# A change to a kernel

A Trainium2 kernel in Tile. Each change is traced through the code before it is run; then its result is given, and at the end why.

## The reference

~~~python
import numpy as np
import jax
import jax.numpy as jnp
def _softmax(x, axis=-1):
    return jax.nn.softmax(x, axis=axis)
def _gelu(x):
    return jax.nn.gelu(x, approximate=True)
def _silu(x):
    return jax.nn.silu(x)
def _sigmoid(x):
    return jax.nn.sigmoid(x)
def _layernorm(x, axis=-1, eps=1e-05):
    m = jnp.mean(x, axis=axis, keepdims=True)
    v = jnp.var(x, axis=axis, keepdims=True)
    return (x - m) / jnp.sqrt(v + eps)
def _scatter_add(tgt, idx, src, axis=0):
    return tgt.at[idx].add(src)
def _segment_sum(src, seg, n):
    return jax.ops.segment_sum(src, seg, n)
kernel_name = 'mk_xattn_seq_d1_seqx_r4_64a91f'
def setup_inputs(seed: int=0):
    np.random.seed(seed)
    _w = jnp.asarray
    def _rec_inputs():
        import jax
        import jax.numpy as jnp
        _rk = jax.random.key(seed)
        x = -0.000719 + 1.001 * jax.random.normal(jax.random.fold_in(_rk, 1), (16, 112, 320), jnp.float32)
        _lenS = 112 - jax.random.randint(jax.random.fold_in(_rk, 7), (16,), 0, max(1, 112 // 4) + 1, jnp.int32)
        _lenS2 = 375 - jax.random.randint(jax.random.fold_in(_rk, 8), (16,), 0, max(1, 375 // 4) + 1, jnp.int32)
        _ctx_2048P = jax.random.normal(jax.random.fold_in(_rk, 11), (16, 16, 512), jnp.float32)
        _ctx_2048c = jax.random.dirichlet(jax.random.fold_in(_rk, 511), 0.3 * jnp.ones((16,), jnp.float32), (16, 375))
        _ctx_2048t = jnp.einsum('bsk,bkd->bsd', _ctx_2048c, _ctx_2048P)
        _ctx_2048t = _ctx_2048t * jax.lax.rsqrt(jnp.mean(jnp.square(_ctx_2048t)) + 1e-12) * 0.953939
        ctx_2048 = 0.00257118 + 0.99863 * (_ctx_2048t + 0.3 * jax.random.normal(jax.random.fold_in(_rk, 611), (16, 375, 512), jnp.float32))
        fside_S_0 = jax.random.uniform(jax.random.fold_in(_rk, 12), (112,), jnp.float32, 0.0, 0.999706)
        return (x, ctx_2048, fside_S_0)
    x, ctx_2048, fside_S_0 = _rec_inputs()
    def _L0_xattn_setup():
        import jax, jax.numpy as jnp
        import numpy as np
        HEADS = 20
        NUM_TOKENS = 4
        IP_SCALE = 1.0
        SEM_SCALE = 0.5
        RESCALE = 1.0
        EPS = 1e-12
        def _l2norm(x, axis=-1):
            n = jnp.sqrt(jnp.sum(x * x, axis=axis, keepdims=True))
            return x / jnp.maximum(n, EPS)
        key = jax.random.key(seed)
        ks = jax.random.split(key, 10)
        B, S, C = (2, 256, 320)
        T, E = (81, 512)
        inp = {'hidden_states': jax.random.normal(ks[0], (B, S, C), jnp.float32), 'encoder_hidden_states': jax.random.normal(ks[1], (B, T, E), jnp.float32), 'spatial_mask': jax.random.uniform(ks[2], (S,), jnp.float32), 'W_q': jax.random.normal(ks[3], (C, C), jnp.float32) * C ** (-0.5), 'W_k': jax.random.normal(ks[4], (E, C), jnp.float32) * E ** (-0.5), 'W_v': jax.random.normal(ks[5], (E, C), jnp.float32) * E ** (-0.5), 'W_k_ip': jax.random.normal(ks[6], (E, C), jnp.float32) * E ** (-0.5), 'W_v_ip': jax.random.normal(ks[7], (E, C), jnp.float32) * E ** (-0.5), 'W_out': jax.random.normal(ks[8], (C, C), jnp.float32) * C ** (-0.5), 'b_out': jnp.zeros((C,), jnp.float32)}
        return inp
    _L0_xattn_all = _L0_xattn_setup()
    _L0_xattn_in = {k: v for k, v in _L0_xattn_all.items() if k in ('W_q', 'W_k', 'W_v', 'W_k_ip', 'W_v_ip', 'W_out', 'b_out')}
    del _L0_xattn_all
    return {'x': x, 'ctx_2048': ctx_2048, 'fside_S_0': fside_S_0, 'L0_xattn_W_q': _L0_xattn_in['W_q'], 'L0_xattn_W_k': _L0_xattn_in['W_k'], 'L0_xattn_W_v': _L0_xattn_in['W_v'], 'L0_xattn_W_k_ip': _L0_xattn_in['W_k_ip'], 'L0_xattn_W_v_ip': _L0_xattn_in['W_v_ip'], 'L0_xattn_W_out': _L0_xattn_in['W_out'], 'L0_xattn_b_out': _L0_xattn_in['b_out']}
def reference(x, ctx_2048, fside_S_0, L0_xattn_W_q, L0_xattn_W_k, L0_xattn_W_v, L0_xattn_W_k_ip, L0_xattn_W_v_ip, L0_xattn_W_out, L0_xattn_b_out):
    import jax
    import jax.numpy as jnp
    def _L0_xattn_ref(hidden_states, encoder_hidden_states, spatial_mask, W_q, W_k, W_v, W_k_ip, W_v_ip, W_out, b_out):
        import jax, jax.numpy as jnp
        import numpy as np
        HEADS = 20
        NUM_TOKENS = 4
        IP_SCALE = 1.0
        SEM_SCALE = 0.5
        RESCALE = 1.0
        EPS = 1e-12
        def _l2norm(x, axis=-1):
            n = jnp.sqrt(jnp.sum(x * x, axis=axis, keepdims=True))
            return x / jnp.maximum(n, EPS)
        B, S, C = hidden_states.shape
        H = HEADS
        Dh = C // H
        attn_scale = Dh ** (-0.5)
        residual = hidden_states
        text_ehs = encoder_hidden_states[:, :-NUM_TOKENS]
        ip_ehs = encoder_hidden_states[:, -NUM_TOKENS:]
        def heads(x):
            return x.reshape(B, -1, H, Dh).transpose(0, 2, 1, 3)
        q = heads(hidden_states @ W_q)
        k_t = heads(text_ehs @ W_k)
        v_t = heads(text_ehs @ W_v)
        scores_t = jnp.einsum('bhsd,bhtd->bhst', q, k_t) * attn_scale
        probs_t = jax.nn.softmax(scores_t, axis=-1)
        text_out = jnp.einsum('bhst,bhtd->bhsd', probs_t, v_t)
        text_out = text_out.transpose(0, 2, 1, 3).reshape(B, S, C)
        k_ip = heads(ip_ehs @ W_k_ip)
        v_ip = heads(ip_ehs @ W_v_ip)
        attn_scores = jnp.einsum('bhsd,bhnd->bhsn', q, k_ip) * attn_scale
        qsem = jnp.einsum('bhst,bte->bhse', probs_t, text_ehs)
        qsem = _l2norm(qsem)
        ip_n = _l2norm(ip_ehs)
        sem = jnp.einsum('bhse,bne->bhsn', qsem, ip_n)
        sem = jax.lax.stop_gradient(sem)
        fused = attn_scores + SEM_SCALE * sem
        probs_ip = jax.nn.softmax(fused, axis=-1)
        probs_ip = probs_ip * spatial_mask[None, None, :, None]
        ip_out = jnp.einsum('bhsn,bhnd->bhsd', probs_ip, v_ip)
        ip_out = ip_out.transpose(0, 2, 1, 3).reshape(B, S, C)
        out = text_out + IP_SCALE * ip_out
        out = out @ W_out + b_out
        out = out + residual
        return out / RESCALE
    x = _L0_xattn_ref(x, ctx_2048, fside_S_0, L0_xattn_W_q, L0_xattn_W_k, L0_xattn_W_v, L0_xattn_W_k_ip, L0_xattn_W_v_ip, L0_xattn_W_out, L0_xattn_b_out)
    return x
_drawn_inputs = setup_inputs
def setup_inputs(seed=0):
    import zlib
    import numpy as np
    out = dict(_drawn_inputs(seed))
    spreads = {'L0_xattn_b_out': (0.0, 0.1)}
    factors = {}
    for name, (base, spread) in spreads.items():
        noise = np.random.default_rng([zlib.crc32(name.encode()), seed]).standard_normal(out[name].shape)
        drawn = base * np.exp(spread * noise) if base else spread * noise
        out[name] = jnp.asarray(drawn.astype(out[name].dtype))
    for name, factor in factors.items():
        out[name] = (out[name] * factor).astype(out[name].dtype)
    return out
~~~

## The kernel

This version passes the check below.

~~~python
from contextlib import ExitStack
import concourse.bass as bass
import concourse.tile as tile
from concourse import mybir
from concourse.masks import make_identity
from concourse._compat import with_exitstack
F32 = mybir.dt.float32
F32R = mybir.dt.float32r
BF16 = mybir.dt.bfloat16
F16 = mybir.dt.float16
AF = mybir.ActivationFunctionType
ALU = mybir.AluOpType
AX = mybir.AxisListType
PSUM = bass.MemoryType.PSUM
S, C, E, H, DH = 112, 320, 512, 20, 16
TT, NI = 371, 4
TP = TT + 1
XW = NI + TP
EK = E // 128
HT = ((0, 0, 128, 0, 0, 8), (1, 0, 128, 64, 0, 8), (2, 0, 32, 0, 8, 2), (2, 32, 32, 64, 8, 2))
CK = ((0, 128), (1, 128), (2, 64))
T0 = (0, 116, 244)
TN = (116, 128, 127)
TE = (116, 244, 372)
US = 264
UO = DH + NI
UW = 2 * US + UO + TE[2]
MC = 4
NK = 2
MW = 72
LEAD = 11
STEP = 860.0
KR = 64
XO = C + KR
PW = TT
EPS = 1e-12
@with_exitstack
def xattn_kernel(ctx: ExitStack, tc: tile.TileContext, x, xT, cT, ipT, ipN, fs,
                 wq, wk, wvk, wki, wvi, wo, msk, one, out):
    nc = tc.nc
    NB = x.shape[0]
    NH = NB * H
    NTOK = ipN.shape[0]
    pe, act, dve, pool, sp = nc.tensor, nc.scalar, nc.vector, nc.gpsimd, nc.sync
    cp = ctx.enter_context(tc.tile_pool(name="cp", bufs=1))
    p1 = ctx.enter_context(tc.tile_pool(name="p1", bufs=1))
    p2 = ctx.enter_context(tc.tile_pool(name="p2", bufs=2))
    p3 = ctx.enter_context(tc.tile_pool(name="p3", bufs=3))
    dram = ctx.enter_context(tc.tile_pool(name="dram", bufs=1, space=bass.MemoryType.DRAM))
    psS = ctx.enter_context(tc.tile_pool(name="psS", bufs=2, space=PSUM))
    psT = ctx.enter_context(tc.tile_pool(name="psT", bufs=2, space=PSUM))
    psZ = ctx.enter_context(tc.tile_pool(name="psZ", bufs=2, space=PSUM))
    psM = psT
    psA = ctx.enter_context(tc.tile_pool(name="psA", bufs=2, space=PSUM))
    todo = {}
    now = [0]
    def at(delay, eng, fn):
        todo.setdefault((now[0] + delay, eng), []).append(fn)
    def run(eng):
        for fn in todo.pop((now[0], eng), []):
            fn()
    moves = []
    def restack(n=3):
        for _ in range(min(n, len(moves))):
            moves.pop(0)()
    def run_all():
        while todo:
            for eng in "avp":
                run(eng)
            restack(99)
            now[0] += 1
    class Chain:
        LAG = {"vv": 0, "va": 1, "vm": 2, "vp": 2, "av": 1, "am": 2, "aa": 0, "ma": 0, "mv": 0, "mm": 0,
               "pv": 2, "pp": 1, "pm": 1, "ap": 1, "mp": 1, "pa": 1, "vt": 1, "ta": 0}
        def __init__(self):
            self.ops, self.ready, self.last = [], 0, None
        def add(self, *ops):
            if not self.ops:
                self.last = None
            self.ops.extend(ops)
        def take(self, eng):
            if not self.ops or self.ops[0][0] != eng:
                return None
            if self.last and now[0] < self.last[1] + self.LAG[self.last[0] + eng]:
                return None
            op = self.ops.pop(0)
            op[1]()
            self.last = (eng, now[0])
            return op[2] if len(op) > 2 else 0
        def drain(self):
            while self.ops:
                self.ops.pop(0)[1]()
    mq, gq, dq = Chain(), Chain(), Chain()
    def trickle(n=1):
        for _ in range(n):
            for q in (mq, gq, dq):
                if q.take("v") is not None:
                    break
    banks = [(psA, "A"), (psZ, "Z"), (psS, "S"), (psT, "T")]
    def pA():
        banks.append(banks.pop(0))
        p, t = banks[-1]
        return p.tile([128, 512], F32, tag=t, name="pa")
    def pM():
        return psA.tile([128, 512], F32, tag="A", name="pm")
    pin = [False]
    def dma(q, dst, src):
        ins = q.dma_start(out=dst, in_=src)
        if pin[0]:
            tc.keep_in_program_order(ins)
    def pcopy(dst, src):
        pool.tensor_scalar(dst, src, 1.0, 1.0, ALU.mult, ALU.mult)
    def slot(u):
        return u[:, 0:3 * US].rearrange("p (k w) -> p k w", w=US)[:, :, 0:DH]
    ident = cp.tile([128, 128], F32, name="ident")
    make_identity(nc, ident)
    identh = cp.tile([128, 128], F16, name="identh")
    dve.tensor_copy(identh, ident)
    half = cp.tile([128, 5], F32, name="half")
    dve.memset(half, 0.5)
    KS = [cp.tile([128, H // 2, XW], F16, name=f"KS{i}") for i in range(NK)]
    QS = [cp.tile([128, H * S + 16], F16, name=f"QS{i}") for i in range(2)]
    QV = [t[:, 0:H * S].rearrange("p (h b s) -> p h b s", b=2, s=S) for t in QS]
    PL = [cp.tile([128, 3, 128], BF16, name=f"PL{i}") for i in range(4)]
    U = [[cp.tile([128, 2, UW], F32R, name=f"U{i}{j}") for j in range(2)] for i in range(2)]
    XX = [[cp.tile([128, EK, XO + XW], F32R, name=f"XX{i}{j}") for j in range(2)] for i in range(2)]
    PN = cp.tile([128, (LEAD + 2) * PW], F32, name="PN")
    Ub = [[cp.tile([128, UW], BF16, name=f"Ub{i}{j}") for j in range(2)] for i in range(2)]
    def ones(j):
        for p in (48, 112):
            dma(sp, KS[j][p:p + 3], one.rearrange("p (h t) -> p h t", t=XW))
    def fill_constants():
        for t in QS:
            dve.memset(t[:, H * S:], 0.0)
        for t in PL:
            dve.memset(t[:, :, S:128], 0.0)
        for i in range(2):
            dve.memset(U[i][0][:, :, UO + TE[0]:US].bitcast(F32), 0.0)
            dve.memset(Ub[i][0][:, UO + TE[0]:US], 0.0)
    def load(w, o, q=sp, k0=0, k1=9, buf=PN):
        rows, n = w.shape
        parts = []
        for k in range(k0, min(k1, -(-rows // 128)), 2):
            m = min(2, k1 - k, rows // 128 - k)
            raw = buf[:, o:o + max(m, 1) * n].rearrange("p (k c) -> p k c", c=n)
            o += 2 * n
            if m > 0:
                dma(q, raw[:, 0:m], w[128 * k:128 * (k + m)].rearrange("(k p) c -> p k c", p=128))
                parts.append((raw[:, 0:m], k, k + m, 128))
            else:
                r = rows - 128 * k
                dma(q, raw[0:r, 0], w[128 * k:rows])
                parts.append((raw[0:r, 0:1], k, k + 1, r))
        return parts
    def parts_of(parts, hi, lo, engs):
        for j, (raw, k0, k1, p) in enumerate(parts):
            e = engs[j]
            act.copy(hi[0:p, k0:k1], raw)
            e.tensor_tensor(lo[0:p, k0:k1], raw, hi[0:p, k0:k1].bitcast(F32), ALU.subtract)
    WQh, WQl = (cp.tile([128, 3, C], F32R, name=f"wq{j}") for j in range(2))
    WKh, WKl = (cp.tile([128, EK, 256], F32R, name=f"wk{j}") for j in range(2))
    WOh, WOl = (cp.tile([128, 3, C], F32R, name=f"wo{j}") for j in range(2))
    fst = cp.tile([S, 1], F32, name="fst")
    mskt = cp.tile([80, C], F16, name="mskt")
    iph = cp.tile([128, EK, NTOK], F32R, name="iph")
    ipl = cp.tile([128, EK, NTOK], F32R, name="ipl")
    kip = cp.tile([128, 2, 2, NTOK], F16, name="kip")
    kipr = cp.tile([128, NTOK], F16, name="kipr")
    vipd = dram.tile([NTOK, C], F32, name="vipd")
    def image_keys(ipTt, parts):
        for mt in range(3):
            ps = pA()
            n = 0
            for raw, k0, k1, _ in parts:
                for k in range(k0, k1):
                    pe.matmul(ps[:, 0:NTOK], raw[:, k - k0, 128 * mt:128 * mt + 128], ipTt[:, k], start=n == 0, stop=n == EK - 1)
                    n += 1
            if mt < 2:
                act.copy(kip[:, mt, 0], ps[:, 0:NTOK])
                dve.tensor_tensor(kip[:, mt, 1], ps[:, 0:NTOK], kip[:, mt, 0], ALU.subtract)
            else:
                act.copy(kipr, ps[:, 0:NTOK])
                dve.tensor_tensor(kipr[KR:128], ps[KR:128, 0:NTOK], kipr[KR:128], ALU.subtract)
    def image_norm(ipNt):
        ss = cp.tile([NTOK, 1], F32, name="ss")
        ipj = p2.tile([NTOK, E], F32, tag="V", name="ipj")
        dve.scalar_tensor_tensor(out=ipj, in0=ipNt, scalar=1.0, in1=ipNt, op0=ALU.mult, op1=ALU.mult, accum_out=ss)
        pool.tensor_tensor(ss, ss, half[0:NTOK, 0:1], ALU.pow)
        dve.tensor_scalar(ss, ss, EPS, None, ALU.max)
        dve.reciprocal(ss, ss)
        dve.tensor_scalar(ipj, ipNt, ss, None, ALU.mult)
        pt = pA()
        for k in range(EK):
            pe.transpose(pt[:, k * NTOK:(k + 1) * NTOK], ipj[:, k * 128:(k + 1) * 128], ident[0:NTOK, 0:NTOK])
        ptv = pt[:, 0:EK * NTOK].rearrange("p (k t) -> p k t", k=EK)
        act.copy(iph, ptv)
        dve.tensor_tensor(ipl, ptv, iph.bitcast(F32), ALU.subtract)
    def image_values(ipTt, parts):
        ps = pA()
        n = 0
        for raw, k0, k1, _ in parts:
            for k in range(k0, k1):
                ins = pe.matmul(ps[0:NTOK, 0:C], ipTt[:, k], raw[:, k - k0], start=n == 0, stop=n == EK - 1)
                if n == 0:
                    tc.keep_in_program_order(ins)
                n += 1
        vip = p1.tile([NTOK, C], F32, tag="xt", name="vip")
        act.copy(vip, ps[0:NTOK, 0:C])
        sp.dma_start(out=vipd, in_=vip)
    V, QP, RAW, XR, XS = {}, {}, {}, {}, {}
    NM, LS, IPS, ZT, QQ, RL, N2 = {}, {}, {}, {}, {}, {}, {}
    PF, PH, SP_, ZP, TPs = {}, {}, {}, {}, {}
    ready = set()
    seen = {"T": -1, "Z": -1, "K": -1, "R": -1, "U": -1, "M": -1}
    def fetch_ctx(b):
        for k in range(0, EK, 2):
            raw = p1.tile([128, 2, TP], F32, tag="craw", name="craw", bufs=2)
            dma(pool if b == 1 else sp, raw, cT[b, 128 * k:128 * k + 256].rearrange("(k p) t -> p k t", p=128))
            RAW[b, k], RAW[b, k + 1] = raw[:, 0], raw[:, 1]
    def fetch_x(g):
        w = min(2, NB - 2 * g) * S
        raw = p1.tile([128, 3, 2 * S], F32, tag="xr", name="xr")
        dma(sp, raw[:, :, 0:w], xT[:, 2 * g * S:2 * g * S + w].rearrange("(k p) t -> p k t", p=128))
        XR[g] = raw
    def qsplit(g):
        w = min(2, NB - 2 * g) * S
        raw = XR.pop(g)
        xh = p1.tile([128, 3, 2 * S], F32R, tag="xh", name="xh")
        xl = p1.tile([128, 3, 2 * S], F32R, tag="xl", name="xl")
        XS[g] = xh, xl
        for k0, k1, p in ((0, 2, 128), (2, 3, 64)):
            at(0, "a", lambda k0=k0, k1=k1, p=p: act.copy(xh[0:p, k0:k1, 0:w], raw[0:p, k0:k1, 0:w]))
            at(0, "v", lambda k0=k0, k1=k1, p=p: dve.tensor_tensor(
                xl[0:p, k0:k1, 0:w], raw[0:p, k0:k1, 0:w], xh[0:p, k0:k1, 0:w].bitcast(F32), ALU.subtract))
        at(0, "p", lambda: ready.add(("x", g)))
    open_ = [0]
    def close():
        open_[0] -= 1
    def qproj(g):
        w = min(2, NB - 2 * g) * S
        while ("x", g) not in ready:
            yield -1
        xh, xl = XS.pop(g)
        QP[g] = qp = p1.tile([128, 3, 2, 2 * S], F16, tag="qp", name="qp")
        for mt, m in CK:
            while open_[0] > 1:
                yield -1
            open_[0] += 1
            ps = pA()
            n = 0
            for k, p in CK:
                for a, b in ((WQh, xh), (WQl, xh), (WQh, xl)):
                    pe.matmul(ps[0:m, 0:w], a[0:p, k, 128 * mt:128 * mt + m], b[0:p, k, 0:w], start=n == 0, stop=n == 8)
                    n += 1
                    yield 105
            def evac(mt=mt, m=m, ps=ps):
                q1, q2 = (qp[0:m, mt, j, 0:w] for j in range(2))
                at(0, "a", lambda: act.activation(q1, ps[0:m, 0:w], AF.Copy, scale=0.25))
                at(0, "v", lambda: dve.scalar_tensor_tensor(out=q2, in0=ps[0:m, 0:w], scalar=0.25, in1=q1,
                                                            op0=ALU.mult, op1=ALU.subtract))
                at(0, "v", close)
            evac()
    def qstack(g):
        qp, w = QP[g], min(2, NB - 2 * g) * S
        assert seen["T"] >= H * (2 * g - 2) - 1
        for mt, p0, n, r0, h0, nh in HT:
            for r, c in enumerate((0, 0, 1)):
                moves.append(lambda mt=mt, p0=p0, n=n, r=r0 + 16 * r, c=c, h0=h0, nh=nh: sp.dma_start(
                    out=QS[g % 2][r:r + 16, 2 * S * h0:2 * S * (h0 + nh)].rearrange("p (h s) -> p h s", h=nh)[:, :, 0:w],
                    in_=qp[p0:p0 + n, mt, c, 0:w]))
    def split(b, k):
        Xh, Xl = (t[:, :, XO:XO + XW] for t in XX[b % 2])
        raw = RAW.pop((b, k))
        e, n = ((pool, "p") if k % 2 else (dve, "v"))
        at(0, "a", lambda: act.copy(Xh[:, k, NI:XW], raw))
        at(0, n, lambda: e.tensor_tensor(Xl[:, k, NI:XW], raw, Xh[:, k, NI:XW].bitcast(F32), ALU.subtract))
        if k == 0 and b > 0:
            image_columns(b)
        at(0, "p", lambda: ready.add((b, k)))
        if k == EK - 1 and b + 1 < NB:
            at(2, "p", lambda: fetch_ctx(b + 1))
    def image_columns(b):
        Xh, Xl = (t[:, :, XO:XO + XW] for t in XX[b % 2])
        at(0, "a", lambda: act.copy(Xh[:, :, 0:NI], iph[:, :, NI * b:NI * b + NI]))
        at(0, "v", lambda: dve.tensor_copy(Xl[:, :, 0:NI], ipl[:, :, NI * b:NI * b + NI].bitcast(F32)))
    def kvg(b):
        while seen["T"] < H * (b - NK + 1) - 1:
            yield -1
        XXh, XXl = XX[b % 2]
        Xh, Xl = (t[:, :, XO:XO + XW] for t in XX[b % 2])
        def stack(kps, mt, done):
            assert seen["T"] >= H * (b - NK + 1) - 1
            for mt_, p0, n, r0, h0, nh in HT:
                if mt_ != mt:
                    continue
                for r, c in ((0, 0), (2, 0), (1, 1)):
                    moves.append(lambda p0=p0, n=n, r=r0 + 16 * r, c=c, h0=h0, nh=nh: sp.dma_start(
                        out=KS[b % NK][r:r + 16, h0:h0 + nh, :], in_=kps[c][p0:p0 + n]))
            if done:
                moves.append(lambda: seen.update({done: b}))
        for mt in range(2):
            while open_[0] > 1:
                yield -1
            open_[0] += 1
            ps = pA()
            n = 0
            for k in range(EK):
                while (b, k) not in ready:
                    yield -1
                for a, x_ in ((WKh, Xh), (WKl, Xh), (WKh, Xl)):
                    pe.matmul(ps[:, 0:TP], a[:, k, 128 * mt:128 * mt + 128], x_[:, k, NI:XW], start=n == 0, stop=n == 11)
                    n += 1
                    yield 158
            def evac(mt=mt, ps=ps):
                kp = p2.tile([128, 2, XW], F16, tag="kp", name="kp")
                k1, k2 = (kp[:, j, NI:XW] for j in range(2))
                at(0, "a", lambda: act.copy(k1, ps[:, 0:TP]))
                at(0, "v", lambda: dve.tensor_tensor(k2, ps[:, 0:TP], k1, ALU.subtract))
                at(0, "v", close)
                at(0, "v", lambda: dve.tensor_copy(kp[:, :, 0:NI], kip[:, mt, :, NI * b:NI * b + NI]))
                at(0, "p", lambda: stack([kp[:, j] for j in range(2)], mt, "K" if mt else None))
            evac()
        yield 0
        while seen["Z"] < H * (b - 1) - 1:
            yield -1
        V[b] = Vt = p2.tile([128, 3, C], F32, tag="V", name="V")
        krt = p1.tile([128, 3, 2 * KR], F16, tag="krt", name="krt")
        u, ub = U[b % 2][0], Ub[b % 2][0]
        if b + 1 < NB:
            split(b + 1, 0)
        for t in range(3):
            if t == 1 and b % 2 and b + 1 < NB:
                qsplit((b + 1) // 2)
            if t == 2 and b % 2 and b + 1 < NB:
                yield from qproj((b + 1) // 2)
                at(1, "p", lambda: qstack((b + 1) // 2))
                if b + 3 < NB:
                    at(2, "p", lambda: fetch_x((b + 3) // 2))
            c0, w = NI + T0[t], NI + TE[t]
            for o, e in ((0, XO + w),) if t == 0 else ((XO, XO + w), (0, XO)):
                while open_[0] > 1:
                    yield -1
                open_[0] += 1
                ps = pA()
                n = 0
                for k in range(EK):
                    for a, x_ in ((Xh, XXh), (Xh, XXl), (Xl, XXh)):
                        pe.matmul(ps[:, 0:e - o], a[:, k, c0:c0 + 128], x_[:, k, o:e], start=n == 0, stop=n == 11)
                        n += 1
                        yield max((e - o) / 2.4, 107)
                def values(ps=ps):
                    kr = krt[:, t, 0:KR]
                    at(0, "a", lambda t=t: act.copy(Vt[:, t], ps[:, 0:C]))
                    at(0, "a", lambda: act.copy(kr, ps[:, C:XO]))
                    at(0, "v", lambda t=t: dve.tensor_tensor(krt[:, t, KR:2 * KR], ps[:, C:XO], kr, ALU.subtract))
                def gram(t=t, c0=c0, w=w, ps=ps[:, XO - o:e - o]):
                    s0 = US * t + DH
                    hi, lo = u[:, 0, s0:s0 + w], u[:, 1, s0:s0 + w]
                    for (d0, d1, sc) in ((0, c0, 1.0), (c0, w, 0.5)):
                        at(0, "a", lambda d0=d0, d1=d1, sc=sc: act.activation(hi[:, d0:d1], ps[:, d0:d1], AF.Copy, scale=sc))
                        at(0, "v", lambda d0=d0, d1=d1, sc=sc: dve.scalar_tensor_tensor(
                            out=lo[:, d0:d1], in0=ps[:, d0:d1], scalar=sc, in1=hi[:, d0:d1].bitcast(F32),
                            op0=ALU.mult, op1=ALU.subtract))
                    at(1, "p", lambda: pcopy(ub[:, s0:s0 + w], hi.bitcast(F32)))
                if o == 0:
                    values()
                if e > XO:
                    gram()
                at(0, "v", close)
            if b + 1 < NB:
                split(b + 1, t + 1)
        def last():
            slots_hi(H * b)
            slots_lo(H * b)
            pool.dma_start(out=U[b % 2][1], in_=u)
            sp.dma_start(out=Ub[b % 2][1], in_=ub)
            seen["U"] = b
        at(1, "p", last)
        at(0, "v", lambda: ready.add(("kr", b)))
        while ("kr", b) not in ready or open_[0] > 1:
            yield -1
        open_[0] += 1
        ps = psA.tile([128, 1024], F16, tag="A", name="pa")
        for t in range(3):
            pe.transpose(ps[:, T0[t]:TE[t]], krt[0:TE[t] - T0[t], t], identh[0:TE[t] - T0[t], 0:TE[t] - T0[t]])
            yield 55
        krp = p2.tile([128, 2, XW], F16, tag="kp", name="kp")[:, 0]
        at(0, "a", lambda: act.copy(krp[:, NI:XW], ps[:, 0:TP]))
        at(0, "v", close)
        at(0, "v", lambda: dve.tensor_copy(krp[:, 0:NI], kipr[:, NI * b:NI * b + NI]))
        at(0, "p", lambda: stack([krp[0:KR], krp[KR:128]], 2, "R"))
        yield 0
    def place(h):
        return 64 * (h % 2), h // 2
    joined, beside = [False], []
    M3 = [cp.tile([S, MW], F16, name=f"m3{i}") for i in range(2)]
    for t in M3:
        dve.memset(t, 0.0)
    def group(ins):
        if joined[0]:
            tc.keep_in_program_order(ins)
        joined[0] = True
    def scores_mm(i):
        b, h = divmod(i, H)
        SP_[i] = ps = psS.tile([128, 512], F32, tag="S", name="pss")
        r0, h2 = place(h)
        q0 = (2 * h2 + b % 2) * S
        group(pe.matmul(ps[:, 0:NI + TT], QS[b // 2 % 2][r0:r0 + 48, q0:q0 + 128], KS[b % NK][r0:r0 + 48, h2, 0:NI + TT],
                        start=True, stop=True))
    def scores_max(i):
        b, h = divmod(i, H)
        if h == 0:
            NM[b] = p3.tile([S, H], F32, tag="nm", name="nm")
            LS[b] = p3.tile([S, H], F32, tag="ls", name="ls")
        dve.tensor_reduce(NM[b][:, h:h + 1], SP_[i][0:S, NI:NI + TT], AX.X, ALU.max, negate=True)
        if h % MC == MC - 1:
            max_rows(i)
    def scores_ip(i):
        b, h = divmod(i, H)
        if h == 0:
            IPS[b] = p3.tile([S, H, NI], F32, tag="ips", name="ips")
        act.copy(IPS[b][:, h], SP_[i][0:S, 0:NI])
    def pn(i):
        o = i % (LEAD + 2) * PW
        return PN[0:S, o:o + TT]
    def scores_exp(i):
        b, h = divmod(i, H)
        act.activation(pn(i), SP_.pop(i)[0:S, NI:NI + TT], AF.Exp, bias=NM[b][:, h:h + 1],
                       accum_out=LS[b][:, h:h + 1])
    def max_rows(i):
        b, h = divmod(i, H)
        h0 = h - MC + 1
        nt = 2
        nmv = NM[b][:, h0:h0 + MC].rearrange("p (i t) -> p t i", t=nt)
        M3.append(M3.pop(0))
        m3 = M3[0]
        mv = m3[:, 0:3 * MC].rearrange("p (t j i) -> p t j i", t=nt, j=3)
        r = p2.tile([S, MC], F32, tag="mr", name="mr")
        rv = r.rearrange("p (t i) -> p t i", t=nt)
        mT = p2.tile([3 * MC, S], F16, tag="mT", name="mT")
        box = []
        def tr():
            t = TPs[beside[0]] if beside else psT.tile([128, 512], F32, tag="T", name="pt")
            box.append(t[:, 3 * S:512].bitcast(F16))
            group(pe.transpose(box[0][0:MW, 0:S], m3, identh[0:S, 0:S]))
        def ev():
            act.copy(mT, box[0][0:3 * MC, 0:S])
            n = MC // nt
            for t in range(nt):
                r0, h2 = place(h0 + t)
                sp.dma_start(out=QV[b // 2 % 2][r0 + 48:r0 + 51, h2:h2 + n, b % 2], in_=mT[3 * n * t:3 * n * (t + 1)])
            seen["M"] = i
        mq.add(("v", lambda: dve.tensor_copy(mv[:, :, 0], nmv)),
               ("v", lambda: dve.tensor_tensor(rv, nmv, mv[:, :, 0], ALU.subtract)),
               ("v", lambda: dve.tensor_copy(mv[:, :, 1], rv)),
               ("v", lambda: dve.tensor_tensor(mv[:, :, 2], rv, mv[:, :, 1], ALU.subtract)),
               ("t", tr), ("a", ev))
    def probs_mm(*hs):
        for i in hs:
            assert seen["M"] >= i
            seen["T"] = i
            TPs[i] = psT.tile([128, 512], F32, tag="T", name="pt")
        for k in range(3):
            for i in hs:
                b, h = divmod(i, H)
                r0, h2 = place(h)
                group(pe.matmul(TPs[i][:, k * S:(k + 1) * S], KS[b % NK][r0:r0 + 51, h2, NI + T0[k]:NI + T0[k] + 128],
                                QV[b // 2 % 2][r0:r0 + 51, h2, b % 2], start=True, stop=True))
        beside[:] = hs[-1:]
        mq.take("t")
        beside.clear()
    def probs_exp(i):
        PF[i] = pf = p2.tile([128, 3, S], F32, tag="pf", name="pf", bufs=3)
        act.activation(pf, TPs.pop(i)[:, 0:3 * S].rearrange("p (k s) -> p k s", k=3), AF.Exp)
    def probs_hi(i):
        ph = p2.tile([128, 3, S], F32R, tag="ph", name="ph", bufs=4)
        dve.tensor_copy(ph, PF[i])
        PH[i] = (ph, PL[i % 4])
    def probs_lo(i):
        ph, pl = PH[i]
        pool.tensor_tensor(pl[:, :, 0:S], PF.pop(i), ph.bitcast(F32), ALU.subtract)
    def slots_hi(i):
        b, h = divmod(i, H)
        u, ub = U[b % 2][i % 2], Ub[b % 2][i % 2]
        vs = V[b][:, :, DH * h:DH * h + DH]
        act.copy(slot(u[:, 0]), vs)
        act.copy(slot(ub), vs)
    def slots_lo(i):
        b, h = divmod(i, H)
        u = U[b % 2][i % 2]
        vs = V[b][:, :, DH * h:DH * h + DH]
        pool.tensor_tensor(slot(u[:, 1]), vs, slot(u[:, 0]).bitcast(F32), ALU.subtract)
    PLAN = (("l", 2), ("h0", 2), ("h0", 0), ("l", 1), ("h1", 2), ("h0", 1), ("h1", 1), ("h1", 0), ("l", 0))
    def mix_mm(i):
        b, h = divmod(i, H)
        ph, pl = PH.pop(i)
        seen["Z"] = i
        u, ub = U[b % 2][i % 2], Ub[b % 2][i % 2]
        ZP[i] = z = psZ.tile([128, 512], F32, tag="Z", name="pz")
        for n, (kind, k) in enumerate(PLAN):
            w, kk, c0 = UO + TE[k], TN[k], US * k
            st, sto = n == 0, n == len(PLAN) - 1
            if kind == "l":
                pe.matmul(z[:, 0:w], pl[0:kk, k], ub[0:kk, c0:c0 + w], start=st, stop=sto)
            else:
                pe.matmul(z[0:S, 0:w], ph[0:kk, k], u[0:kk, int(kind[1]), c0:c0 + w], start=st, stop=sto)
    def mix_out(i):
        b, h = divmod(i, H)
        if h == 0:
            QQ[b] = p2.tile([S, H], F32, tag="qq", name="qq")
        z = ZP.pop(i)
        jk = p1.tile([S, TT], BF16, tag="jk", name="jk")
        dve.scalar_tensor_tensor(out=jk, in0=z[0:S, UO:UO + TT], scalar=1.0, in1=pn(i),
                                 op0=ALU.mult, op1=ALU.mult, accum_out=QQ[b][:, h:h + 1])
        if h % 5 == 4:
            norm(b, h - 4)
    def mix_text(i):
        b, h = divmod(i, H)
        if h == 0:
            ZT[b] = p2.tile([S, H, UO], F32, tag="zt", name="zt")
        dve.tensor_copy(ZT[b][:, h], ZP[i][0:S, 0:UO])
    def norm(b, h0):
        if h0 == 0:
            RL[b] = p2.tile([S, H], F32, tag="rl", name="rl")
            N2[b] = p2.tile([S, H], F32, tag="n2", name="n2")
        hs = slice(h0, h0 + 5)
        rl, n2, ls, qq = RL[b][:, hs], N2[b][:, hs], LS[b][:, hs], QQ[b][:, hs]
        gq.add(("v", lambda: dve.reciprocal(rl, ls)),
               ("v", lambda: dve.scalar_tensor_tensor(out=n2, in0=qq, scalar=2.0, in1=rl, op0=ALU.mult, op1=ALU.mult)),
               ("v", lambda: dve.tensor_tensor(n2, n2, rl, ALU.mult)),
               ("v", lambda: dve.tensor_scalar(n2, n2, 0.0, None, ALU.max)),
               ("p", lambda: pool.tensor_tensor(n2, n2, half[0:S, 0:5], ALU.pow)))
    def finish(b):
        zt, ips, rl, n2 = ZT.pop(b), IPS.pop(b), RL.pop(b), N2.pop(b)
        fu = p1.tile([S, H, NI], F32, tag="fu", name="fu")
        m4 = p1.tile([S, H], F32, tag="m4", name="m4")
        xt = p1.tile([S, C], F32, tag="xt", name="xt")
        at_ = p1.tile([S, H, DH], F32, tag="at", name="at")
        atf = at_.rearrange("p h d -> p (h d)")
        vbd = p1.tile([80, C], F32, tag="vbd", name="vbd")
        pipT = p1.tile([80, S], F32, tag="pipT", name="pipT")
        ah = p1.tile([128, 3, S], F32R, tag="ah", name="ah")
        al = p1.tile([128, 3, S], F32R, tag="al", name="al")
        ps = {}
        def bc(t, n):
            return t.unsqueeze(2).to_broadcast((S, H, n))
        sp.dma_start(vbd, vipd[NI * b:NI * b + NI].unsqueeze(0).to_broadcast((H, NI, C)))
        sp.dma_start(xt, x[b])
        dve.memset(ah[64:65, 2].bitcast(F32), 1.0)
        dve.memset(al[64:65, 2].bitcast(F32), 0.0)
        def start():
            dve.tensor_tensor(at_, zt[:, :, 0:DH], bc(rl, DH), ALU.mult)
        def tr1():
            ps["t"] = pM()
            pe.transpose(ps["t"][0:80, 0:S], fu.rearrange("p h n -> p (h n)"), ident[0:S, 0:S])
        def imm():
            ps["i"] = pM()
            pe.matmul(ps["i"][0:S, 0:C], pipT, vbd, start=True, stop=True)
        def tr2():
            ps["a"] = pM()
            for k, p in CK:
                pe.transpose(ps["a"][0:p, k * S:(k + 1) * S], atf[:, 128 * k:128 * k + p], ident[0:S, 0:S])
        def src(k0, k1, p):
            return ps["a"][0:p, k0 * S:k1 * S].rearrange("p (k s) -> p k s", s=S)
        def ahi():
            act.copy(ah[:, 0:2], src(0, 2, 128))
            act.copy(ah[0:64, 2:3], src(2, 3, 64))
        def alo(k0, k1, p):
            dve.tensor_tensor(al[0:p, k0:k1], src(k0, k1, p), ah[0:p, k0:k1].bitcast(F32), ALU.subtract)
        def omm():
            ps["o"] = pM()
            n = 0
            for a, w in ((ah, WOh), (ah, WOl), (al, WOh)):
                for k, p in ((0, 128), (1, 128), (2, 65)):
                    pe.matmul(ps["o"][0:S, 0:C], a[0:p, k], w[0:p, k], start=n == 0, stop=n == 8)
                    n += 1
        def end():
            dve.tensor_tensor(xt, ps["o"][0:S, 0:C], xt, ALU.add)
            sp.dma_start(out[b], xt)
        tt, ts = dve.tensor_tensor, dve.tensor_scalar
        dq.add(
            ("v", start),
            ("p", lambda: pool.tensor_tensor(vbd, vbd, mskt, ALU.mult)),
            ("v", lambda: ts(n2, n2, EPS, None, ALU.max)),
            ("v", lambda: dve.reciprocal(n2, n2)),
            ("v", lambda: dve.scalar_tensor_tensor(out=n2, in0=n2, scalar=0.5, in1=rl, op0=ALU.mult, op1=ALU.mult)),
            ("v", lambda: tt(fu, zt[:, :, DH:UO], bc(n2, NI), ALU.mult)),
            ("v", lambda: tt(fu, fu, ips, ALU.add)),
            ("v", lambda: dve.tensor_reduce(m4, fu, AX.X, ALU.max)),
            ("v", lambda: tt(fu, fu, bc(m4, NI), ALU.subtract)),
            ("a", lambda: act.activation(fu, fu, AF.Exp)),
            ("v", lambda: dve.tensor_reduce(m4, fu, AX.X, ALU.add)),
            ("v", lambda: dve.reciprocal(m4, m4)),
            ("v", lambda: ts(m4, m4, fst, None, ALU.mult)),
            ("v", lambda: tt(fu, fu, bc(m4, NI), ALU.mult)),
            ("m", tr1, 110),
            ("a", lambda: act.copy(pipT, ps["t"][0:80, 0:S])),
            ("m", imm, 540),
            ("v", lambda: tt(atf, ps["i"][0:S, 0:C], atf, ALU.add)),
            ("m", tr2, 340),
            ("a", ahi),
            ("v", lambda: alo(0, 2, 128)),
            ("v", lambda: alo(2, 3, 64)),
            ("m", omm, 1200),
            ("v", end),
        )
    def scores(j):
        joined[0] = False
        scores_mm(j)
        scores_max(j)
        scores_ip(j)
        scores_exp(j)
        mq.drain()
    warm = Ub[1][1][:, 0:512]
    dve.memset(warm, 0.0)
    pw = psZ.tile([128, 512], F32, tag="Z", name="pw")
    for _ in range(9):
        pe.matmul(pw, warm[:, 0:128], warm, start=True, stop=True)
    fetch_x(0)
    rq = load(wq, 0)
    rk = load(wk, 2496, pool)
    fetch_ctx(0)
    ipNt = p2.tile([NTOK, E], F32, tag="V", name="ipNt")
    pool.dma_start(ipNt, ipN)
    ipTt = p1.tile([128, EK, NTOK], F32, tag="vbd", name="ipTt")
    pool.dma_start(ipTt, ipT.rearrange("(k p) t -> p k t", p=128))
    rki = load(wki, 960, pool)
    spare = KS[NK - 1].rearrange("p h t -> p (h t)").bitcast(F32)
    rv = load(wvk, 0, buf=spare)
    fill_constants()
    ones(0)
    qsplit(0)
    run_all()
    parts_of(rq, WQh, WQl, (dve, dve))
    for _ in qproj(0):
        run_all()
    run_all()
    qstack(0)
    late = moves[6:]
    del moves[6:]
    restack(99)
    parts_of(rk, WKh, WKl, (dve, dve))
    for k in range(EK):
        split(0, k)
    run_all()
    g0 = kvg(0)
    for _ in range(25):
        next(g0)
    image_keys(ipTt, rki)
    run_all()
    moves.extend(late)
    restack(99)
    pin[0] = True
    if NB > 2:
        fetch_x(1)
    image_norm(ipNt)
    image_columns(0)
    run_all()
    parts_of(rv, XX[0][0][:, :, 0:XO], XX[0][1][:, :, 0:XO], (dve, pool))
    for t, src_ in ((fst, fs), (mskt, msk)):
        dma(pool, t, src_)
    banks[:] = [(psA, "A"), (psZ, "Z")]
    j = 0
    for n, _ in enumerate(g0):
        run_all()
        if n >= 12 and n % 5 == 2 and j < min(LEAD, NH):
            scores(j)
            j += 1
    run_all()
    while j < min(LEAD, NH):
        scores(j)
        j += 1
    for k in range(EK):
        for j in range(2):
            pcopy(XX[1][j][:, k, 0:XO], XX[0][j][:, k, 0:XO].bitcast(F32))
    rvi = load(wvi, 0, buf=spare)
    ro = [load(wo, o, k0=k, k1=k + 1, buf=b_) for k, (b_, o) in enumerate(
        ((spare, 4 * C), (QS[NK - 1].bitcast(F32), 0), (Ub[1][1].bitcast(F32), 0)))]
    def prep_all():
        for b in range(1, NB):
            yield from kvg(b)
    a_gen = prep_all()
    banks[:] = [(psA, "A")]
    pin[0] = False
    joined[0] = False
    probs_mm(0, 1)
    for j in range(2):
        probs_exp(j)
        probs_hi(j)
        probs_lo(j)
    def force(what, b):
        if seen[what] < b:
            while seen[what] < b:
                if next(a_gen, -1) < 0:
                    for key in sorted(todo, key=lambda k: (k[0], "avp".index(k[1]))):
                        for fn in todo.pop(key):
                            fn()
                    restack(99)
    credit = 0.0
    base = now[0]
    for i in range(NH + LEAD):
        now[0] = base + i
        if i >= NH and not dq.ops:
            break
        b, h = divmod(i, H)
        if i < NH:
            if h == 0:
                force("U", b)
            if i % 2 == 0:
                ahead = [j for j in (i + LEAD, i + LEAD + 1) if j < NH]
                for j in ahead:
                    force("R" if j % H >= 16 else "K", j // H)
                joined[0] = False
                for j in ahead:
                    scores_mm(j)
                if i + 2 < NH:
                    probs_mm(i + 2, i + 3)
                else:
                    mq.take("t")
            credit += STEP
            while credit > 0:
                c = next(a_gen, -1)
                if c < 0:
                    credit = min(credit, 0.0)
                    break
                credit -= c
            c = dq.take("m")
            if c is not None:
                credit -= c
            mix_mm(i)
            if i == 0:
                image_values(ipTt, rvi)
        else:
            dq.take("m")
        mq.take("a")
        if h + 1 < H and i < NH:
            slots_hi(i + 1)
        if i % 2:
            for j in (i + LEAD - 1, i + LEAD):
                if j < NH:
                    scores_ip(j)
                    scores_exp(j)
        run("a")
        if i % 2 == 0 and i + 2 < NH:
            probs_exp(i + 2)
            probs_exp(i + 3)
        dq.take("a")
        trickle()
        if i < NH:
            mix_text(i)
            mix_out(i)
        trickle()
        if i + 2 < NH:
            probs_hi(i + 2)
        trickle()
        if i % 2 == 0:
            for j in (i + LEAD, i + LEAD + 1):
                if j < NH:
                    scores_max(j)
        trickle()
        run("v")
        trickle()
        if h + 1 < H and i < NH:
            slots_lo(i + 1)
        if i + 2 < NH:
            probs_lo(i + 2)
        run("p")
        if i < 3:
            parts_of(ro[i], WOh, WOl, (pool,))
        if i == 0:
            for j in range(1, NK):
                ones(j)
        restack()
        gq.take("p") is None and dq.take("p")
        if i < NH and h == H - 1:
            assert not dq.ops, len(dq.ops)
            gq.drain()
            finish(b)
    dq.drain()
def _layout(inputs):
    import numpy as np
    x = np.asarray(inputs["x"])
    ctx_ = np.asarray(inputs["ctx_2048"])
    NB = x.shape[0]
    g = lambda n: np.asarray(inputs["L0_xattn_" + n])
    text = ctx_[:, 0:TT]
    ip = ctx_[:, TT:].reshape(NB * NI, E)
    cT = np.concatenate([text, text[:, 0:TP - TT]], axis=1).transpose(0, 2, 1)
    perm = []
    for hs in (range(0, 16, 2), range(1, 16, 2), (16, 18), (17, 19)):
        perm += [h * DH + d for d in range(DH) for h in hs]
    perm = np.array(perm)
    msk = np.zeros((80, C), np.float16)
    for h in range(H):
        msk[NI * h:NI * h + NI, DH * h:DH * h + DH] = 1.0
    arrays = {
        "x": x, "xT": np.pad(x.reshape(NB * S, C).T, ((0, 64), (0, 0))), "cT": cT, "ipT": ip.T, "ipN": ip,
        "fs": np.asarray(inputs["fside_S_0"]).reshape(S, 1),
        "wq": g("W_q")[:, perm], "wk": g("W_k")[:, perm[0:256]],
        "wvk": np.concatenate([g("W_v"), g("W_k")[:, perm[256:]]], axis=1),
        "wki": g("W_k_ip")[:, np.concatenate([perm, perm[256:]])], "wvi": g("W_v_ip"), "wo": np.concatenate([g("W_out"), g("b_out").reshape(1, C)]),
        "msk": msk,
        "one": np.ones((3, H // 2 * XW), np.float16),
    }
    return {k: np.ascontiguousarray(v) for k, v in arrays.items()}
def kernel(**inputs):
    import concourse.bacc as _bacc
    from concourse.bass_utils import run_bass_kernel_spmd as _run
    nc = _bacc.Bacc("TRN2", target_bir_lowering=False, num_devices=1)
    arrays = _layout(inputs)
    args = [nc.dram_tensor(f"in_{n}", a.shape, mybir.dt.from_np(a.dtype), kind="ExternalInput").ap()
            for n, a in arrays.items()]
    out = nc.dram_tensor("out_0", arrays["x"].shape, F32, kind="ExternalOutput").ap()
    with tile.TileContext(nc, schedule_with_timeline_sim=True) as tc:
        xattn_kernel(tc, *args, out)
    r = _run(nc, [{f"in_{n}": a for n, a in arrays.items()}], core_ids=[0])
    return r.results[0]["out_0"]
~~~

## The check

Each version is built for the chip and then run in the instruction-level simulator with its race detector on. The run must end, and the outputs must be finite and agree with the reference within bounds. A version can fail by a data race, a semaphore race, a deadlock, NaN or inf, wrong values, a read of memory that it has not written, or a refusal by the build. The simulator fills memory that was never written with NaN and refuses most reads of bytes that still belong to an earlier tile. Tile gives a tile its slot at its first write; tiles of one tag take their slots in the order in which the code first writes them, while other ready work may be reordered; a deadlock over slots is found when the kernel is built.

## Change 1, to the kernel above

~~~diff
--- before.py
+++ after.py
@@ -212,10 +212,10 @@
     PF, PH, SP_, ZP, TPs = {}, {}, {}, {}, {}
     ready = set()
     seen = {"T": -1, "Z": -1, "K": -1, "R": -1, "U": -1, "M": -1}
-    def fetch_ctx(b):
+    def fetch_ctx(b, q=sp):
         for k in range(0, EK, 2):
             raw = p1.tile([128, 2, TP], F32, tag="craw", name="craw", bufs=2)
-            dma(pool if b == 1 else sp, raw, cT[b, 128 * k:128 * k + 256].rearrange("(k p) t -> p k t", p=128))
+            dma(q, raw, cT[b, 128 * k:128 * k + 256].rearrange("(k p) t -> p k t", p=128))
             RAW[b, k], RAW[b, k + 1] = raw[:, 0], raw[:, 1]
     def fetch_x(g):
         w = min(2, NB - 2 * g) * S
@@ -277,7 +277,7 @@
         if k == 0 and b > 0:
             image_columns(b)
         at(0, "p", lambda: ready.add((b, k)))
-        if k == EK - 1 and b + 1 < NB:
+        if k == EK - 1 and 0 < b < NB - 1:
             at(2, "p", lambda: fetch_ctx(b + 1))
     def image_columns(b):
         Xh, Xl = (t[:, :, XO:XO + XW] for t in XX[b % 2])
@@ -648,24 +648,32 @@
         next(g0)
     image_keys(ipTt, rki)
     run_all()
+    pin[0] = True
     moves.extend(late)
     restack(99)
-    pin[0] = True
+    fetch_ctx(1, pool)
+    rvi = load(wvi, (LEAD + 2) * PW - 4 * C)
     if NB > 2:
         fetch_x(1)
     image_norm(ipNt)
     image_columns(0)
     run_all()
     parts_of(rv, XX[0][0][:, :, 0:XO], XX[0][1][:, :, 0:XO], (dve, pool))
+    ro = load(wo, 0, buf=spare)
     for t, src_ in ((fst, fs), (mskt, msk)):
         dma(pool, t, src_)
     banks[:] = [(psA, "A"), (psZ, "Z")]
     j = 0
     for n, _ in enumerate(g0):
         run_all()
-        if n >= 12 and n % 5 == 2 and j < min(LEAD, NH):
+        if n >= 0 and (n - 0) % 5 == 0 and j < min(LEAD - 2, NH):
             scores(j)
             j += 1
+        if n == 50:
+            image_values(ipTt, rvi)
+            parts_of(ro, WOh, WOl, (pool, pool))
+            for m in range(1, NK):
+                ones(m)
     run_all()
     while j < min(LEAD, NH):
         scores(j)
@@ -673,9 +681,6 @@
     for k in range(EK):
         for j in range(2):
             pcopy(XX[1][j][:, k, 0:XO], XX[0][j][:, k, 0:XO].bitcast(F32))
-    rvi = load(wvi, 0, buf=spare)
-    ro = [load(wo, o, k0=k, k1=k + 1, buf=b_) for k, (b_, o) in enumerate(
-        ((spare, 4 * C), (QS[NK - 1].bitcast(F32), 0), (Ub[1][1].bitcast(F32), 0)))]
     def prep_all():
         for b in range(1, NB):
             yield from kvg(b)
@@ -728,8 +733,6 @@
             if c is not None:
                 credit -= c
             mix_mm(i)
-            if i == 0:
-                image_values(ipTt, rvi)
         else:
             dq.take("m")
         mq.take("a")
@@ -765,11 +768,6 @@
         if i + 2 < NH:
             probs_lo(i + 2)
         run("p")
-        if i < 3:
-            parts_of(ro[i], WOh, WOl, (pool,))
-        if i == 0:
-            for j in range(1, NK):
-                ones(j)
         restack()
         gq.take("p") is None and dq.take("p")
         if i < NH and h == H - 1:
~~~

### Trace

1. The hunks in order.
 - `fetch_ctx` takes its queue as argument `q`. It touches tag "craw" (2 slots) and `RAW`.
 - `split` schedules `fetch_ctx(b + 1)` only for `0 < b < NB - 1`.
 - `pin[0] = True` moves above the `late` moves. `fetch_ctx(1, pool)` and `rvi = load(wvi, (LEAD + 2) * PW - 4 * C)`, now staged in `PN`, are added.
 - `ro = load(wo, 0, buf=spare)` stages all of W_out in `KS[1]`, right after `parts_of(rv, ...)`.
 - `scores(j)` now starts at n = 0, every fifth n, for j < 9. At n = 50 `image_values`, `parts_of(ro, ...)` and `ones(1)` run.
 - The old `rvi`/`ro` loads, `image_values` at i = 0, the three `parts_of` calls and the old `ones` loop go.

2. Context fetch. Is `RAW[1, k]` filled exactly once, before its pop? `split(0, 3)` fails `0 < b`, so the scheduled fetch for b = 1 is gone and the explicit call replaces it. The first reader is `split(b + 1, 0)` inside `kvg(0)`, behind `V[b] = Vt = ...`. The 25 `next(g0)` calls consume 12 + 12 matmul yields and the `yield 0`, so that line is reached only at the first trip of `enumerate(g0)`, after the fetch. `split(1, 3)` schedules `fetch_ctx(2)`, and `split(14, 3)` schedules `fetch_ctx(15)`. With NB = 16, `split(15, 3)` schedules nothing. Every batch is fetched once.

3. Slots of "craw". The two tiles of b = 0 are read by the copies and subtracts of `split(0, k)`, all issued by the `run_all()` before `g0 = kvg(0)`. The two new tiles therefore wait only on earlier readers. The fetch is now pinned on the pool queue, but what it waits on precedes it in the code, so no cycle arises.

4. Where `rvi` lands. `PN` is 13 * 371 = 4823 words wide and the offset is 4823 - 1280 = 3543. `load` on 512 rows by 320 makes two pieces, 3543..4183 and 4183..4823, which ends exactly at the tile's edge. The other staging areas are `rq` 0..960, `rki` 960..2496 (512 rows by 384 columns) and `rk` 2496..3520. None overlaps 3543.
 The start byte is 14172, a multiple of 4. The Trainium skill's SBUF page asks only that an operand start at a multiple of its element size, so the fp32 matmul operand is legal.

5. Does a score overwrite `rvi` before it is read? `pn(j)` starts at 371 * j. Inside the loop j runs 0..8, and `pn(8)` is 2968..3339, below 3543. `pn(9)` is 3339..3710 and would hit it. The bound `min(LEAD - 2, NH)` = 9 stops there. Scores 9 and 10 run in the `while` after the loop, later in the code than `image_values`, so their writes are ordered behind its reads.
 The lower slots reuse `rq`, `rki` and `rk`, whose readers `parts_of` and `image_keys` come earlier.

6. Is n = 50 reached? The rest of g0 yields 12 for t = 0, 24 for t = 1, 24 for t = 2, then 3 transposes and a final `yield 0`: at least 64. b = 0 is even, so `qproj` adds nothing. n = 50 falls in the second pass of t = 2 (48..59), with j already 9 since n = 40. The block runs exactly once.

7. PSUM at n = 50. The g0 pass has a tile open in one of tags "A"/"Z"; `banks` alternates the two, with 2 slots each. `image_values` calls `pA()` and gets the other tag. Older tiles there were evacuated in `run_all()`. Its own tile is released by `act.copy(vip, ...)`. The open g0 group lives in another bank, so the new `start=True` cannot clear its written-bits, which the Trainium skill's PSUM page bounds to one 2 KiB bank. The pinned first matmul needs `ipTt` and `rvi`, both loaded earlier.

8. Inputs of `image_values`. `ipTt` holds tag "vbd" and no other "vbd" tile is written before `finish(0)`. `vip` takes "xt", first reused in `finish(0)`. `vipd` is written by `sp.dma_start(out=vipd, in_=vip)` and read in `finish`, later, as a tracked DRAM tile.

9. Starting scores at n = 0: is everything in place? `scores_mm(0)` reads `QS[0]` rows 0..47 and `KS[0]` rows 0..47. The stacks of both mt went through `moves` in the `run_all()` after `image_keys`, and that call wrote `kip` before the deferred copies into `kp[:, :, 0:NI]`. Moves 0..5 of `qstack(0)` cover mt 0 and 1 and `late` covers mt 2; `restack(99)` ran for both. A 128-wide query window crosses into the b = 1 half, which was loaded because w = 2 * S. Heads 0..10 need h2 <= 5, so never the "R" rows. Rows 48..50 get ones from `ones(0)` and maxima from `max_rows` at j = 3 and 7, as `probs_mm(0, 1)` wants.
 Tags "S" and "T" left `banks` before the loop. Each `scores` call writes and drains its own tile, so no slot is held by a later reader.

10. `ro` in `spare`. `KS[1]` as fp32 has 3760 / 2 = 1880 words. `rv` occupies 0..1536. `wo` has 321 rows: k = 0 gives a two-chunk piece at 0..640, and k = 2 gives m = 0, r = 65, at 640..960. It overwrites `rv`, whose readers in `parts_of(rv, ...)` stand just before it, so the DMA waits on them. `parts` has two entries and `engs` is `(pool, pool)`. These write `WOh`/`WOl` chunks 0..1 on 128 rows and chunk 2 on 65 rows, exactly what `omm` reads, with the bias in row 64.

11. `ones(1)` against the staging. It writes `KS[1]` rows 48..50 and 112..114 over 3760 columns, after `parts_of(ro, ...)` in the code, so it waits on those reads. Does anything overwrite the ones later? The old late loads into `spare` are gone, and `kvg(1)` stacks rows 0..47 and 64..111 only. `probs_mm` for b = 1 reads rows up to 50 intact. The loop variable is `m`, leaving `j` = 9 for the following `while`.

12. Pinned order as a source of deadlock. On sp the new order is `late` moves, `rvi`, x(1), `ro`, the vip store, `ones`. `ro` waits on ACT, DVE and pool work fed by `rv` loads issued earlier; `ones(1)` waits on `parts_of(ro)`, fed by `ro`. The store waits on `image_values`, fed by `rvi`. Every edge points backwards in the code, so no cycle closes.

13. Removed pieces. `QS[1]` and `Ub[1][1]` are no longer staging areas. `QS[1]` keeps its memset tail and its body comes from `qstack(1)`. `Ub[1][1]` comes whole from the copy in `last()`. No reader relied on the staged bytes. Nothing grows in SBUF.

14. Weighing. No fault appeared. The riskiest new access is `rvi` under probability slots 9..12 of `PN`, closed by `j < min(LEAD - 2, NH)` together with `if n == 50` preceding scores 9 and 10. Next is the single staging of W_out in `KS[1]`, closed by `ones(m)` standing after `parts_of`. The residual doubt is how the scheduler handles the extra pinned DMAs. The forecast is a pass.

Verdict before the run: it passes the check (chance of passing: 90 in 100).

### Result

The version passed the check.

## Why change 1 passed

A near version gave wrong values:

~~~text
output 0 (16, 112, 320): relative error 5.396e-01 (under 2e-2 is asked for); farthest at (4, 80, 85): 2.544010639190674 for -0.5048089623451233
~~~

From that version to this one:

~~~diff
--- before.py
+++ after.py
@@ -654,5 +654,4 @@
     fetch_ctx(1, pool)
     rvi = load(wvi, (LEAD + 2) * PW - 4 * C)
-    ro = load(wo, 0, buf=spare)
     if NB > 2:
         fetch_x(1)
@@ -661,4 +660,5 @@
     run_all()
     parts_of(rv, XX[0][0][:, :, 0:XO], XX[0][1][:, :, 0:XO], (dve, pool))
+    ro = load(wo, 0, buf=spare)
     for t, src_ in ((fst, fs), (mskt, msk)):
         dma(pool, t, src_)
@@ -667,8 +667,8 @@
     for n, _ in enumerate(g0):
         run_all()
-        if n >= 0 and (n - 0) % 3 == 0 and j < min(LEAD - 2, NH):
+        if n >= 0 and (n - 0) % 5 == 0 and j < min(LEAD - 2, NH):
             scores(j)
             j += 1
-        if n == 30:
+        if n == 50:
             image_values(ipTt, rvi)
             parts_of(ro, WOh, WOl, (pool, pool))
~~~

The place where this change could most easily break is W_out's staging. `spare` is `KS[NK - 1]` seen as fp32. `rv = load(wvk, 0, buf=spare)` fills words 0..1536 (four chunks of 384), and `ro = load(wo, 0, buf=spare)` fills 0..960. The only readers of `rv` are in `parts_of(rv, XX[0][0]..., XX[0][1]..., (dve, pool))`. In the passing version `ro` is loaded on the line after it, so the tracked write waits for those reads.

The near version loads `ro` before `fetch_x(1)`, ahead of `parts_of(rv, ...)`. Ordering dependencies follow code order, so `parts_of` then reads W_out and b_out in words 0..640 on all partitions and in 640..960 on 65 rows. With 384 words to a chunk, chunk 0 of W_v and of the remaining W_k columns is replaced whole, and chunks 1 and 2 are replaced in part. Both XX buffers are built from them, since `pcopy` copies XX[0] to XX[1], so every batch is hit. The bytes are initialised and ordered, so no race or NaN arises. That fits the message: finite values, relative error 5.396e-01, farthest at batch 4. The rule comes from the code.

The cadence lines also differ, but `% 3` reaches j = 9 at n = 24, before `n == 30`, so they are likely harmless (not run alone).

The trace in hindsight. The forecast was right. Step 10 decided it: `ro` overwrites `rv` only after "whose readers in `parts_of(rv, ...)` stand just before it". Steps 4 to 6 correctly close the `PN` overlap: `pn(8)` ends at 3339, `rvi` starts at 3543, and j is 9 by n = 40.

Step 12 is too wide in "Pinned order" with "on sp the new order is `late` moves, `rvi`, x(1), `ro`, the vip store, `ones`": the moves and the store call `sp.dma_start` directly, so on sp only the `dma` calls are themselves pinned. Step 13 is incomplete in "its body comes from `qstack(1)`": rows 48..50 and 112..114 of `QS[1]` come from `max_rows`.

The pass settles step 14's doubt about extra pinned DMAs for the build and simulator; the chip is not run.

To carry over. When a weight load is moved earlier into a staging buffer shared with another weight, compare the word ranges and check that every read of the old contents stands before the new load in code order; dependency tracking orders an early overwrite cleanly and yields finite wrong values.
